# A change to a kernel

A Trainium2 kernel in Tile for eight cores. Each change is traced through the code before it is run; then its result is given, and at the end why.

## The inputs

From the reference program:

~~~python
kernel_name = 'mk_conv_seq_d2_conv_nhwc512_r2_66afb5'
~~~

The reference program's inputs, by name, type and shape, before any split over the cores:

~~~text
x: bfloat16 [2, 32, 32, 256]
L0_conv_gamma: bfloat16 [256]
L0_conv_beta: bfloat16 [256]
L0_conv_wq: bfloat16 [256, 256]
L0_conv_bq: bfloat16 [256]
L0_conv_wk: bfloat16 [256, 256]
L0_conv_bk: bfloat16 [256]
L0_conv_wv: bfloat16 [256, 256]
L0_conv_bv: bfloat16 [256]
L0_conv_wp: bfloat16 [256, 256]
L0_conv_bp: bfloat16 [256]
L1_conv_gn_gamma: bfloat16 [256]
L1_conv_gn_beta: bfloat16 [256]
L1_conv_wq: bfloat16 [256, 256]
L1_conv_bq: bfloat16 [256]
L1_conv_wk: bfloat16 [256, 256]
L1_conv_bk: bfloat16 [256]
L1_conv_wv: bfloat16 [256, 256]
L1_conv_bv: bfloat16 [256]
L1_conv_wo: bfloat16 [256, 256]
L1_conv_bo: bfloat16 [256]
~~~

## The kernel

This version passes the check below.

~~~python
import numpy as np
import concourse.bass as bass
import concourse.tile as tile
from concourse import mybir
from concourse.libnrt import (
    PhysicalAddress,
    get_dma_mask_from_physical,
    logical_to_physical_core_id,
)
from concourse.masks import make_identity
BF = mybir.dt.bfloat16
F32 = mybir.dt.float32
ACTF = mybir.ActivationFunctionType
OP = mybir.AluOpType
ENG = mybir.EngineType
AX = mybir.AxisListType
N = 1024
C = 256
NQ = 256
P = 128
SCALE = 1.0 / 16.0
def input_shard_spec():
    return {"x": ("core_a", None, None, None)}
def _peer(arm, rank):
    phys = logical_to_physical_core_id(
        arm.logical - arm.logical % 8 + rank, arm.node_id_4, trn_type="TRN2"
    )
    pa = PhysicalAddress.from_phys(phys)
    return pa, get_dma_mask_from_physical(arm.pa.phys, phys)
def kernel(tc: tile.TileContext, ins: dict, outs: list) -> None:
    nc = tc.nc
    x = ins["x"].rearrange("b h w c -> (b h w) c")
    out = outs[0].rearrange("b h w c -> (b h w) c")
    W = [
        {k: ins[f"L0_conv_{k}"] for k in ("gamma", "beta", "bq", "bv", "bp", "wq", "wk", "wv", "wp")},
        {
            "gamma": ins["L1_conv_gn_gamma"], "beta": ins["L1_conv_gn_beta"],
            "bq": ins["L1_conv_bq"], "bv": ins["L1_conv_bv"], "bp": ins["L1_conv_bo"],
            "wq": ins["L1_conv_wq"], "wk": ins["L1_conv_wk"], "wv": ins["L1_conv_wv"],
            "wp": ins["L1_conv_wo"],
        },
    ]
    EPS = [1e-5, 1e-6]
    VEC = ("gamma", "beta", "bq", "bv", "bp")
    GA, BE, BQ, BV, BP = range(5)
    with (
        tc.sbuf_pool(name="sb", bufs=1) as sb,
        tc.psum_pool(name="ps", bufs=6) as ps,
        tc.psum_pool(name="pm", bufs=2) as pm,
        tc.manual_schedule(),
    ):
        def pt(name, shape, dtype=F32):
            return ps.tile(list(shape), dtype, name=name, tag="b")
        def mt(name, shape, dtype=F32):
            return pm.tile(list(shape), dtype, name=name, tag="m")
        def mm(o, l, r, start, stop, skip=False):
            nc.tensor.matmul(o, l, r, start=start, stop=stop, skip_group_check=skip)
        def warm(o, n):
            for _ in range(n):
                mm(o, ones[:, 0:P], ones[:, 0:o.shape[-1]], True, True)
        xp = sb.tile([P, 8, C + 4], BF, name="xp")
        xs = xp[:, :, 2:C + 2]
        xr = x.rearrange("(j p) c -> p j c", p=P)
        w = [{k: sb.tile([P, 2, C], BF, name=f"{k}{L}") for k in ("wq", "wk", "wv", "wp")} for L in range(2)]
        vrow = [sb.tile([5, C], BF, name=f"vrow{L}") for L in range(2)]
        ident = sb.tile([P, P], BF, name="ident")
        identf = sb.tile([P, P], F32, name="identf")
        gm = sb.tile([P, P], F32, name="gm_sb")
        gmN = sb.tile([P, P], F32, name="gmN")
        ones = sb.tile([P, 512], BF, name="ones")
        def loadw(eng, L, k):
            eng.dma_start(out=w[L][k][:], in_=W[L][k].rearrange("(h p) d -> p h d", p=P))
        nc.vector.memset(ident[:], 0.0)
        nc.vector.memset(ones[:], 1.0)
        nc.vector.memset(gm[:], 0.125)
        nc.scalar.preload_act_table_set("natural_log_exp_and_others")
        nc.vector.memset(xp[:, :, 1:2], 1.0)
        nc.vector.memset(xp[:, :, C + 2:C + 3], 1.0)
        for q in range(4):
            nc.sync.dma_start(out=xs[:, 2 * q:2 * q + 2, :], in_=xr[:, 2 * q:2 * q + 2, :])
        loadw(nc.sync, 0, "wk")
        loadw(nc.sync, 0, "wq")
        for i in (BV,):
            nc.sync.dma_start(out=vrow[0][i:i + 1, :], in_=W[0][VEC[i]][None, :])
        for k in ("wv", "wp"):
            loadw(nc.sync, 0, k)
        for k in ("wk", "wq", "wv", "wp"):
            loadw(nc.sync, 1, k)
        for i, k in enumerate(VEC):
            nc.sync.dma_start(out=vrow[1][i:i + 1, :], in_=W[1][k][None, :])
        tpid = nc.tensor.partition_id() % 4
        make_identity(nc, ident[:], nomemset=True)
        for i in (GA, BE, BQ, BP):
            nc.gpsimd.dma_start(out=vrow[0][i:i + 1, :], in_=W[0][VEC[i]][None, :])
        gm3 = gm[:].rearrange("p (b i) -> p b i", i=8)
        nc.gpsimd.affine_select(out=gm3, in_=gm3, compare_op=OP.is_ge, fill=0.0, base=0,
                                pattern=[[-8, 16], [0, 8]], channel_multiplier=1)
        nc.gpsimd.affine_select(out=gm3, in_=gm3, compare_op=OP.is_ge, fill=0.0, base=7,
                                pattern=[[8, 16], [0, 8]], channel_multiplier=-1)
        nc.vector.tensor_copy(identf[:], ident[:])
        nc.vector.tensor_scalar(out=gmN[:], in0=gm[:], scalar1=1.0 / N, scalar2=None, op0=OP.mult)
        kT = [sb.tile([P, 2, 2, P], BF, name=f"kT{k}") for k in range(4)]
        vX = [sb.tile([P, 2, C], BF, name=f"vX{k}") for k in range(4)]
        sS = sb.tile([P, 9, 4], F32, name="sS")
        nc.vector.memset(sS[:, 8, 0:4:2], 0.0)
        nc.vector.memset(sS[:, 8, 1:4:2], EPS[1] * N)
        gat = sb.tile([P, 8, 2, C], BF, name="gat")
        own = sb.tile([P, 2, C], BF, name="own")
        wqk = [sb.tile([P, 2, C], BF, name=f"wqk{L}") for L in range(2)]
        wvpa = [sb.tile([P, 2, C], BF, name=f"wvpa{L}") for L in range(2)]
        rq = [sb.tile([P, 2], F32, name=f"rq{L}") for L in range(2)]
        vcol = [sb.tile([P, 2, 5], F32, name=f"vcol{L}") for L in range(2)]
        vcolb = [sb.tile([P, 2, 5], BF, name=f"vcolb{L}") for L in range(2)]
        wkT, wqT, wvT = [None, None], [None, None], [None, None]
        def evac(eng, dst, src):
            if eng is nc.scalar:
                nc.scalar.copy(dst, src)
            else:
                eng.tensor_copy(dst, src)
        def wtrans(L, k):
            p = pt(f"p{k}T{L}", (P, 2, C), BF)
            for dh in range(2):
                for ch in range(2):
                    nc.tensor.transpose(p[:, dh, ch * P:(ch + 1) * P], w[L][k][:, ch, dh * P:(dh + 1) * P], ident[:])
            return p
        def wevac(L, k, p, eng):
            t = sb.tile([P, 2, C], BF, name=f"{k}T{L}")
            evac(eng, t[:], p[:])
            return t
        def wkevac(L, p, eng):
            t = sb.tile([P, 2, C], BF, name=f"wkT{L}")
            if eng is nc.scalar:
                nc.scalar.activation(t[:], p[:], ACTF.Copy, scale=SCALE)
            else:
                eng.tensor_scalar(out=t[:], in0=p[:], scalar1=SCALE, scalar2=None, op0=OP.mult)
            return t
        def rowscale(dst, src, col, eng):
            if eng is nc.scalar:
                nc.scalar.activation(dst, src, ACTF.Identity, scale=col)
            else:
                eng.tensor_scalar(out=dst, in0=src, scalar1=col, scalar2=None, op0=OP.mult)
        def vecs(L, p, start):
            for h in range(2):
                mm(p[:, 5 * h:5 * h + 5], vrow[L][:, h * P:(h + 1) * P], ident[0:5, 0:5], start and h == 0, True, True)
        def vecs2(L, p):
            v = p.rearrange("p (h v) -> p h v", v=5)
            nc.vector.tensor_copy(vcolb[L][:], v)
            nc.vector.tensor_copy(vcol[L][:], v)
        def qb1(L, p):
            for dh in range(2):
                for ch in range(2):
                    mm(p[:, dh:dh + 1], w[L]["wq"][:, ch, dh * P:(dh + 1) * P], vcolb[L][:, ch, BE:BE + 1],
                       False, ch == 1, True)
        def qb2(L, p):
            t = sb.tile([P, 2], BF, name=f"tq{L}")
            nc.vector.tensor_tensor(out=t[:], in0=p, in1=vcol[L][:, :, BQ], op=OP.add)
            return t
        def qb3(L, p, t):
            for ch in range(2):
                for dh in range(2):
                    mm(p[:, ch:ch + 1], wkT[L][:, dh, ch * P:(ch + 1) * P], t[:, dh:dh + 1], False, dh == 1, True)
        def wprod(lT, r, name):
            p = [pt(f"{name}{ch}", (P, C)) for ch in range(2)]
            for ch in range(2):
                for dh in range(2):
                    mm(p[ch][:], lT[:, dh, ch * P:(ch + 1) * P], r[:, dh, :], dh == 0, dh == 1)
            return p
        def wprod1(lT, r, name, alloc=pt):
            p = alloc(name, (P, 2, C))
            for ch in range(2):
                for dh in range(2):
                    mm(p[:, ch, :], lT[:, dh, ch * P:(ch + 1) * P], r[:, dh, :], ch == 0 and dh == 0, dh == 1, True)
            return p
        def xnorm(L, t, xm):
            xn = sb.tile([P, 2, NQ], BF, name=f"xn{L}")
            for h in range(2):
                nc.vector.tensor_scalar(out=xn[:, h, :], in0=xm(h), scalar1=t["mu"][:, h:h + 1],
                                        scalar2=t["rstd"][:, h:h + 1], op0=OP.subtract, op1=OP.mult)
            return xn
        def acols(L, t):
            t["a"] = sb.tile([P, 2], F32, name=f"a{L}")
            t["ra"] = sb.tile([P, 2], F32, name=f"rqa{L}")
            nc.vector.tensor_mul(t["a"][:], t["rstd"][:], vcol[L][:, :, GA])
            nc.vector.tensor_tensor(out=t["ra"][:], in0=rq[L][:], in1=t["a"][:], op=OP.mult)
        def q_mm(L, xn, qt):
            pq = [pt(f"pq{L}{qt}{eh}", (P, P)) for eh in range(2)]
            for eh in (1, 0):
                for h in range(2):
                    mm(pq[eh][:], wqk[L][:, h, eh * P:(eh + 1) * P], xn[:, h, qt * P:(qt + 1) * P], h == 0, h == 1)
            return pq
        def q_ev(L, t, pq, qt):
            qT = sb.tile([P, 2, P], BF, name=f"qT{L}{qt}")
            nc.scalar.activation(qT[:, 1, :], pq[1][:], ACTF.Identity, bias=t["ra"][:, 1:2], scale=t["a"][:, 1:2])
            nc.vector.tensor_scalar(out=qT[:, 0, :], in0=pq[0][:], scalar1=rq[L][:, 0:1],
                                    scalar2=t["a"][:, 0:1], op0=OP.add, op1=OP.mult)
            return qT
        def tvec(L, bb, p):
            for dh in range(2):
                for ch in range(2):
                    mm(p[:, dh:dh + 1], w[L]["wv"][:, ch, dh * P:(dh + 1) * P], bb[:, ch:ch + 1],
                       ch == 0 and dh == 0, ch == 1, True)
            return p
        def tvec2(L, p):
            tv = sb.tile([P, 2], BF, name=f"tv{L}")
            nc.vector.tensor_tensor(out=tv[:], in0=p[:, 0:2], in1=vcol[L][:, :, BV], op=OP.add)
            return tv
        class Att:
            def __init__(s, L, qT, chunks):
                s.L, s.qT, s.chunks = L, qT, chunks
                s.S, s.pPT, s.nmax = {}, {}, [0, 0]
                s.Pm = [sb.tile([P, 8, P], BF, name=f"P{L}{qt}") for qt in range(2)]
                s.PT = [sb.tile([P, 8, P], BF, name=f"PT{L}{qt}") for qt in range(2)]
                s.l = [sb.tile([P, 2], F32, name=f"l{L}{qt}") for qt in range(2)]
                s.nb = [sb.tile([P, 4], F32, name=f"nb{L}{qt}") for qt in range(2)]
            def score(s, qt, g, parts=1):
                t = s.S[qt, g] = pt(f"S{s.L}{qt}{g}", (P, 512))
                first = True
                wd = 512 // parts
                for k in range(parts):
                    for h in range(2):
                        for (c0, cw, rhs) in s.chunks[g]:
                            lo, hi = max(c0, k * wd), min(c0 + cw, (k + 1) * wd)
                            if lo < hi:
                                mm(t[:, lo:hi], s.qT[qt][:, h, :], rhs(h, lo - c0, hi - c0), first, h == 1, True)
                                first = False
            def rowmax(s, qt, g, parts=1):
                wd = 512 // parts
                for k in range(parts):
                    i = s.nmax[qt]
                    s.nmax[qt] += 1
                    nc.vector.reduce_max(s.nb[qt][:, i:i + 1], s.S[qt, g][:, k * wd:(k + 1) * wd], axis=AX.X)
            def halfmax(s, qt, g):
                nc.vector.reduce_max(s.nb[qt][:, g:g + 1], s.S[qt, g][:], axis=AX.X, negate=True)
            def negmax(s, qt):
                nb = s.nb[qt]
                nc.vector.reduce_max(nb[:, 3:4], nb[:, 0:s.nmax[qt]], axis=AX.X, negate=True)
            def exp(s, qt, g):
                nc.scalar.activation(s.Pm[qt][:, 4 * g:4 * g + 4, :], s.S[qt, g][:].rearrange("p (k n) -> p k n", n=P),
                                     ACTF.Exp, bias=s.nb[qt][:, 3:4] if s.L == 0 else s.nb[qt][:, g:g + 1],
                                     accum_out=s.l[qt][:, g:g + 1])
            def trans(s, qt, lo, hi):
                p = s.pPT[qt, lo] = pt(f"pPT{s.L}{qt}{lo}", (P, hi - lo, P), BF)
                for i in range(lo, hi):
                    nc.tensor.transpose(p[:, i - lo, :], s.Pm[qt][:, i, :], ident[:])
            def trans2(s, qt, lo, hi, eng):
                evac(eng, s.PT[qt][:, lo:hi, :], s.pPT[qt, lo][:])
        xT = sb.tile([P, 2, N], BF, name="xT")
        pw = mt("warm0", (P, 512))
        warm(pw[:], 1)
        groups = [list(range(8))]
        shared = [t[:] for t in kT[1:] + vX[1:]] + [sS[:], gat[:]]
        with tc.collective(replica_groups=groups, shared_outs=shared, sems=9) as cc:
            sA, sB, sX = cc.sems[0:3]
            sG = (cc.sems[3:6], cc.sems[6:9])
            gpid = nc.gpsimd.partition_id() % 4
            pG = [pt(f"pG{h}", (P, P + 1)) for h in range(2)]
            def gram(j, h):
                mm(pG[h][:], xs[:, j, h * P:(h + 1) * P], xp[:, j, 1 + h * (P + 1):(h + 1) * (P + 1) + 1], j == 0, j == 7)
            warm(pw[:, 0:P], 1)
            for jp in range(4):
                for h in range(2):
                    for j in (2 * jp, 2 * jp + 1):
                        gram(j, h)
            pk = wtrans(0, "wk")
            pq_ = wtrans(0, "wq")
            mv = sb.tile([P, 2, 2], F32, name="mv")
            jk = sb.tile([P, P], F32, name="jk")
            for h in range(2):
                nc.vector.tensor_tensor_reduce(out=jk[:], in0=pG[h][:, 1 - h:P + 1 - h], in1=identf[:], scale=1.0, scalar=EPS[0] * N,
                                               op0=OP.mult, op1=OP.add, accum_out=mv[:, h, 1:2])
                nc.vector.tensor_copy(mv[:, h, 0:1], pG[h][:, h * P:h * P + 1])
            wkT[0] = wkevac(0, pk, nc.scalar)
            wqT[0] = wevac(0, "wq", pq_, nc.scalar)
            pg0 = mt("pg0", (P, 4))
            mm(pg0[:], gmN[:], mv[:].rearrange("p h s -> p (h s)"), True, True)
            pxo = [pt(f"pxo{h}", (P, 2, P), BF) for h in range(2)]
            for h in range(2):
                for jj in range(2):
                    nc.tensor.transpose(pxo[h][:, jj, :],
                                        xs[:, bass.ds(tpid * 2 + jj, 1), h * P:(h + 1) * P].rearrange("p o c -> p (o c)"),
                                        ident[:])
            n0 = {n: sb.tile([P, 2], F32, name=f"{n}0") for n in ("nv", "lv", "rstd")}
            mu0 = sb.tile([P, 2], F32, name="mu0")
            n0["mu"] = mu0[:]
            for h in range(2):
                nc.vector.tensor_scalar(out=n0["nv"][:, h:h + 1], in0=pg0[:, 2 * h:2 * h + 1],
                                        scalar1=pg0[:, 2 * h:2 * h + 1], scalar2=pg0[:, 2 * h + 1:2 * h + 2],
                                        op0=OP.mult, op1=OP.subtract)
            nc.scalar.activation(n0["lv"][:], n0["nv"][:], ACTF.Ln, scale=-1.0)
            nc.scalar.activation(n0["rstd"][:], n0["lv"][:], ACTF.Exp, scale=-0.5)
            pxT = {}
            def xtrans(g, h, alloc=pt):
                p = pxT[g, h] = alloc(f"pxT{g}{h}", (P, 4, P), BF)
                for i in range(4):
                    nc.tensor.transpose(p[:, i, :], xs[:, 4 * g + i, h * P:(h + 1) * P], ident[:])
            def xtev(g, h, eng):
                evac(eng, xT[:, h, g * 512:(g + 1) * 512], pxT[g, h][:].rearrange("p i n -> p (i n)"))
            xtrans(0, 0)
            nc.vector.tensor_copy(mu0[:], pg0[:, 0:4:2])
            vq0 = mt("vq0", (P, 16))
            vecs(0, vq0[:, 0:10], True)
            vecs2(0, vq0[:, 0:10])
            xtev(0, 0, nc.vector)
            pwqk = wprod(wqT[0], wkT[0], "pwqk0")
            qb1(0, vq0[:, 10:12])
            for h in range(2):
                rowscale(wqk[0][:, h, :], pwqk[h][:], vcol[0][:, h, GA:GA + 1], nc.scalar)
            xn = sb.tile([P, 2, NQ], BF, name="xn0")
            def xn0(h):
                nc.vector.tensor_scalar(out=xn[:, h, :], in0=pxo[h][:].rearrange("p t n -> p (t n)"),
                                        scalar1=mu0[:, h:h + 1], scalar2=n0["rstd"][:, h:h + 1],
                                        op0=OP.subtract, op1=OP.mult)
            xn0(0)
            tq = qb2(0, vq0[:, 10:12])
            xn0(1)
            xtrans(0, 1)
            xtrans(1, 0)
            qb3(0, vq0[:, 12:14], tq)
            n0["a"] = sb.tile([P, 2], F32, name="a0")
            n0["ra"] = sb.tile([P, 2], F32, name="rqa0")
            ma0 = sb.tile([P, 2], F32, name="ma0")
            bb0 = sb.tile([P, 2], BF, name="bb0")
            nc.vector.tensor_mul(n0["a"][:], n0["rstd"][:], vcol[0][:, :, GA])
            nc.vector.tensor_copy(rq[0][:], vq0[:, 12:14])
            nc.vector.tensor_tensor(out=ma0[:], in0=n0["mu"], in1=n0["a"][:], op=OP.mult)
            nc.vector.tensor_tensor(out=n0["ra"][:], in0=rq[0][:], in1=n0["a"][:], op=OP.mult)
            xtev(0, 1, nc.scalar)
            pqs = [q_mm(0, xn, qt) for qt in range(2)]
            xtrans(1, 1, mt)
            qT0 = [None, None]
            qT0[0] = q_ev(0, n0, pqs[0], 0)
            xtev(1, 0, nc.scalar)
            xtev(1, 1, nc.vector)
            qT0[1] = q_ev(0, n0, pqs[1], 1)
            nc.vector.tensor_tensor(out=bb0[:], in0=vcol[0][:, :, BE], in1=ma0[:], op=OP.subtract)
            xoT = sb.tile([P, 2, NQ], BF, name="xoT")
            nc.gpsimd.tensor_copy(xoT[:], xT[:, :, bass.ds(gpid * NQ, NQ)])
            A = Att(0, qT0, [[(0, 512, (lambda h, lo, hi, g=g: xT[:, h, g * 512 + lo:g * 512 + hi]))] for g in range(2)])
            A.score(0, 0, 2)
            A.rowmax(0, 0)
            A.score(0, 1)
            p = wtrans(0, "wv")
            wvT[0] = wevac(0, "wv", p, nc.scalar)
            A.score(1, 0)
            A.rowmax(0, 1)
            A.negmax(0)
            A.score(1, 1)
            A.exp(0, 0)
            A.rowmax(1, 0)
            A.rowmax(1, 1)
            A.exp(0, 1)
            A.negmax(1)
            A.exp(1, 0)
            A.exp(1, 1)
            pwv = wprod1(wvT[0], w[0]["wp"], "pwvp0", mt)
            for h in range(2):
                rowscale(wvpa[0][:, h, :], pwv[:, h, :], n0["a"][:, h:h + 1], nc.scalar)
            ptc0 = mt("ptc0", (P, 4))
            ptv0 = tvec(0, bb0, ptc0)
            zT0 = sb.tile([P, 2, 2, P], BF, name="zT0")
            po, rlb = [None] * 2, [None] * 2
            sq = sb.tile([P, P], BF, name="sq")
            sqv = sb.tile([P, P], BF, name="sqv")
            pxt = {}
            def pv_0(qt, lo, hi):
                if lo == 0:
                    po[qt] = pt(f"po0{qt}", (P, 2, P))
                for kt in range(lo, hi):
                    for h in range(2):
                        mm(po[qt][:, h, :], xs[:, kt, h * P:(h + 1) * P], A.PT[qt][:, kt, :],
                           kt == 0 and h == 0, kt == 7, True)
            rl0 = [sb.tile([P, 1], F32, name=f"rl0{qt}") for qt in range(2)]
            dg = [sb.tile([P, P], BF, name=f"dg{qt}") for qt in range(2)]
            def rl_recip(qt):
                ls = sb.tile([P, 1], F32, name=f"ls0{qt}")
                nc.vector.tensor_tensor(out=ls[:], in0=A.l[qt][:, 0:1], in1=A.l[qt][:, 1:2], op=OP.add)
                nc.vector.reciprocal(rl0[qt][:], ls[:])
            def rl_diag(qt):
                nc.vector.tensor_scalar(out=dg[qt][:], in0=ident[:], scalar1=rl0[qt][:], scalar2=None, op0=OP.mult)
            def rl_bcast(qt):
                prl = pt(f"prl{qt}", (P, P))
                mm(prl[:], ones[:, 0:P], dg[qt][:], True, True)
                rlb[qt] = sb.tile([P, P], F32, name=f"rlb{qt}")
                nc.scalar.copy(rlb[qt][:], prl[:])
            def z0(qt):
                nc.vector.tensor_tensor(out=zT0[:, qt, :, :], in0=po[qt][:],
                                        in1=rlb[qt][:, None, :].to_broadcast([P, 2, P]), op=OP.mult)
            def keys(qt):
                for eh in (1, 0):
                    pxt[qt, eh] = pt(f"pxt{qt}{eh}", (P, P))
                mm(pxt[qt, 1][:], ident[:], xoT[:, 1, qt * P:(qt + 1) * P], True, False)
                for eh in (1, 0):
                    for h in range(2):
                        mm(pxt[qt, eh][:], wvpa[0][:, h, eh * P:(eh + 1) * P], zT0[:, qt, h, :],
                           eh == 0 and h == 0, h == 1)
            def keys2(qt):
                k = kT[0][:, qt, :, :]
                nc.scalar.activation(k[:, 1, :], pxt[qt, 1][:], ACTF.Identity, bias=cc0[:, 1:2],
                                     accum_out=sS[:, qt, 2:3])
                nc.vector.scalar_tensor_tensor(out=k[:, 0, :], in0=pxt[qt, 0][:], scalar=cc0[:, 0:1],
                                               in1=xoT[:, 0, qt * P:(qt + 1) * P],
                                               op0=OP.add, op1=OP.add, accum_out=sS[:, qt, 0:1])
                nc.scalar.activation(sq[:], pxt[qt, 1][:], ACTF.Square, bias=cc0[:, 1:2], accum_out=sS[:, qt, 3:4])
                nc.vector.tensor_tensor_reduce(out=sqv[:], in0=k[:, 0, :], in1=k[:, 0, :], scale=1.0, scalar=0.0,
                                               op0=OP.mult, op1=OP.add, accum_out=sS[:, qt, 1:2])
            A.trans(0, 0, 4)
            A.trans2(0, 0, 4, nc.vector)
            tv0 = tvec2(0, ptv0)
            A.trans(0, 4, 8)
            A.trans2(0, 4, 8, nc.vector)
            for eh in range(2):
                for dh in range(2):
                    mm(ptc0[:, 2 + eh:3 + eh], w[0]["wp"][:, dh, eh * P:(eh + 1) * P], tv0[:, dh:dh + 1], False, dh == 1, True)
            pv_0(0, 0, 4)
            rl_recip(0)
            rl_diag(0)
            A.trans(1, 0, 4)
            A.trans2(1, 0, 4, nc.vector)
            pv_0(0, 4, 6)
            cc0 = sb.tile([P, 2], F32, name="cc0")
            rl_recip(1)
            A.trans(1, 4, 8)
            A.trans2(1, 4, 8, nc.vector)
            rl_diag(1)
            pv_0(0, 6, 8)
            rl_bcast(0)
            pv_0(1, 0, 4)
            nc.vector.tensor_tensor(out=cc0[:], in0=ptc0[:, 2:4], in1=vcol[0][:, :, BP], op=OP.add)
            z0(0)
            pv_0(1, 4, 6)
            rl_bcast(1)
            pv_0(1, 6, 8)
            keys(0)
            z0(1)
            keys2(0)
            keys(1)
            keys2(1)
            pk = wtrans(1, "wk")
            pq_ = wtrans(1, "wq")
            wkT[1] = wkevac(1, pk, nc.scalar)
            wqT[1] = wevac(1, "wq", pq_, nc.vector)
            pm1 = mt("pm1", (P, 16))
            vecs(1, pm1[:, 0:10], True)
            pwvT = wtrans(1, "wv")
            vecs2(1, pm1[:, 0:10])
            wvT[1] = wevac(1, "wv", pwvT, nc.vector)
            px1 = pt("px1", (P, 2, C), BF)
            for qt in range(2):
                for h in range(2):
                    nc.tensor.transpose(px1[:, qt, h * P:(h + 1) * P], kT[0][:, qt, h, :], ident[:])
            x1n = sb.tile([P, 2, C], BF, name="x1n")
            evac(nc.vector, x1n[:], px1[:])
            qb1(1, pm1[:, 10:12])
            tq = qb2(1, pm1[:, 10:12])
            def xfer(m, src, dst, pa, sem):
                return bass.RemoteDMATransfer(dma_engine_mask=m, src=src,
                                              dst=bass.Dst(dst, rid=pa.rid, pnc=pa.pnc, write_sem=sem.sem))
            def send(arm, src, dsts, sems):
                for k, sub in ((2, 0x00FF), (3, 0xFF00), (1, 0xFFFF)):
                    pa, mask = _peer(arm, (arm.logical % 8) ^ k)
                    assert mask & sub == sub
                    cc.remote_dma_fused([xfer(sub, src, dsts(k), pa, sems(k))])
            for arm in tc.SwitchCoreId([ENG.Pool], n=128):
                send(arm, sS[:, 0:2, :], lambda k: sS[:, 2 * k:2 * k + 2, :], lambda k: sB)
                send(arm, kT[0][:], lambda k: kT[k][:], lambda k: sA)
            cc.wait_inc(sB, 32, acquire=[sS[:, 2:8, :]])
            pg1 = mt("pg1", (P, 36))
            mm(pg1[:], gmN[:], sS[:].rearrange("p k s -> p (k s)"), True, True)
            pwqk = wprod1(wqT[1], wkT[1], "pwqk1")
            qb3(1, pm1[:, 12:14], tq)
            pwvp1 = wprod(wvT[1], w[1]["wp"], "pwvp1")
            warm(mt("warm4", (P, 512))[:], 2)
            pgs1 = sb.tile([P, 4], F32, name="pgs1")
            nc.vector.reduce_sum(pgs1[:], pg1[:].rearrange("p (k s) -> p s k", s=4), axis=AX.X)
            n1 = {n: sb.tile([P, 2], F32, name=f"{n}1") for n in ("m2", "nv", "lv", "rstd")}
            n1["mu"] = pgs1[:, 0:4:2]
            nc.vector.tensor_tensor(out=n1["m2"][:], in0=n1["mu"], in1=n1["mu"], op=OP.mult)
            nc.vector.tensor_tensor(out=n1["nv"][:], in0=pgs1[:, 1:4:2], in1=n1["m2"][:], op=OP.subtract)
            nc.scalar.activation(n1["lv"][:], n1["nv"][:], ACTF.Ln)
            nc.scalar.activation(n1["rstd"][:], n1["lv"][:], ACTF.Exp, scale=-0.5)
            rowscale(wqk[1][:, 0, :], pwqk[:, 0, :], vcol[1][:, 0, GA:GA + 1], nc.scalar)
            rowscale(wqk[1][:, 1, :], pwqk[:, 1, :], vcol[1][:, 1, GA:GA + 1], nc.scalar)
            nc.vector.tensor_copy(rq[1][:], pm1[:, 12:14])
            n1["a"] = sb.tile([P, 2], F32, name="a1")
            nc.vector.tensor_mul(n1["a"][:], n1["rstd"][:], vcol[1][:, :, GA])
            xn = xnorm(1, n1, lambda h: kT[0][:, :, h, :])
            n1["ra"] = sb.tile([P, 2], F32, name="rqa1")
            nc.vector.tensor_tensor(out=n1["ra"][:], in0=rq[1][:], in1=n1["a"][:], op=OP.mult)
            ma1 = sb.tile([P, 2], F32, name="ma1")
            bb1 = sb.tile([P, 2], BF, name="bb1")
            nc.vector.tensor_tensor(out=ma1[:], in0=n1["mu"], in1=n1["a"][:], op=OP.mult)
            for h, eng in enumerate((nc.scalar, nc.vector)):
                rowscale(wvpa[1][:, h, :], pwvp1[h][:], n1["a"][:, h:h + 1], eng)
            nc.vector.tensor_tensor(out=bb1[:], in0=vcol[1][:, :, BE], in1=ma1[:], op=OP.subtract)
            pqs = [q_mm(1, xn, qt) for qt in range(2)]
            qT1 = [q_ev(1, n1, pqs[qt], qt) for qt in range(2)]
            pvx = [None, None]
            def vown(qt):
                pvx[qt] = pt(f"pvx{qt}", (P, C))
                for h in range(2):
                    mm(pvx[qt][:], kT[0][:, qt, h, :], wvpa[1][:, h, :], h == 0, h == 1)
                nc.scalar.copy(vX[0][:, qt, :], pvx[qt][:])
            vown(0)
            ptv1 = tvec(1, bb1, mt("ptv1", (P, 2)))
            tv1 = tvec2(1, ptv1)
            vown(1)
            for arm in tc.SwitchCoreId([ENG.Pool], n=128):
                for qt in range(2):
                    send(arm, vX[0][:, qt, :], lambda k: vX[k][:, qt, :], lambda k: sX)
            cc.wait_inc(sA, 32, acquire=[kT[k][:] for k in range(1, 4)])
            A = Att(1, qT1,
                    [[(i * NQ, NQ, (lambda h, lo, hi, k=2 * g + i: kT[k][:, lo // P:hi // P, h, :])) for i in range(2)]
                     for g in range(2)])
            A.score(0, 0, 2)
            A.halfmax(0, 0)
            A.score(0, 1)
            A.halfmax(0, 1)
            A.score(1, 0)
            A.exp(0, 0)
            A.halfmax(1, 0)
            A.score(1, 1)
            pcr1 = mt("pcr1", (P, C))
            mm(pcr1[:], tv1[:, 0:1].to_broadcast([P, P]), w[1]["wp"][:, 0, :], True, False)
            for h in range(2):
                mm(pcr1[:, h * P:(h + 1) * P], vcolb[1][:, h, BP:BP + 1].to_broadcast([P, P]), ident[:], False, False, True)
            mm(pcr1[:], tv1[:, 1:2].to_broadcast([P, P]), w[1]["wp"][:, 1, :], False, True)
            cr1 = sb.tile([P, C], F32, name="cr1")
            A.exp(0, 1)
            nc.scalar.copy(cr1[:], pcr1[:])
            r1 = sb.tile([P, 2, C], F32, name="r1")
            for t in range(2):
                nc.gpsimd.tensor_tensor(out=r1[:, t, :], in0=x1n[:, t, :], in1=cr1[:], op=OP.add)
            f1 = [sb.tile([P, 2], F32, name=f"f1{qt}") for qt in range(2)]
            nm1 = sb.tile([P, 2], F32, name="nm1")
            g1 = [sb.tile([P, 2], F32, name=f"g1{qt}") for qt in range(2)]
            lj = sb.tile([P, 2], F32, name="lj")
            ls1 = sb.tile([P, 2], F32, name="ls1")
            rl1 = sb.tile([P, 2], F32, name="rl1")
            def fac0(qt):
                nc.vector.tensor_tensor(out=nm1[:, qt:qt + 1], in0=A.nb[qt][:, 0:1], in1=A.nb[qt][:, 1:2], op=OP.min)
            def fac1(qt):
                nc.scalar.activation(f1[qt][:], A.nb[qt][:, 0:2], ACTF.Exp, bias=nm1[:, qt:qt + 1], scale=-1.0)
            def fac2(qt):
                nc.vector.tensor_tensor_reduce(out=lj[:], in0=f1[qt][:], in1=A.l[qt][:, 0:2], scale=1.0, scalar=0.0,
                                               op0=OP.mult, op1=OP.add, accum_out=ls1[:, qt:qt + 1])
            def fac3(qt):
                nc.vector.reciprocal(rl1[:, qt:qt + 1], ls1[:, qt:qt + 1])
            def fac4(qt, eng):
                eng.tensor_scalar(out=g1[qt][:], in0=f1[qt][:], scalar1=rl1[:, qt:qt + 1], scalar2=None, op0=OP.mult)
            fac0(0)
            A.halfmax(1, 1)
            fac1(0)
            A.exp(1, 0)
            fac0(1)
            fac2(0)
            A.exp(1, 1)
            fac1(1)
            cc.wait_inc(sX, 64, acquire=[vX[k][:] for k in range(1, 4)])
            po1 = {}
            tA = [sb.tile([P, C], F32, name=f"tA{qt}") for qt in range(2)]
            def pv_1(qt, g, lo=0, hi=4):
                if lo == 0:
                    po1[qt, g] = pt(f"po1{qt}{g}", (P, C))
                for i in range(lo, hi):
                    kt = 4 * g + i
                    mm(po1[qt, g][:], A.PT[qt][:, kt, :], vX[kt // 2][:, kt % 2, :], i == 0, i == 3)
            def part(qt):
                nc.vector.scalar_tensor_tensor(out=tA[qt][:], in0=po1[qt, 0][:], scalar=g1[qt][:, 0:1], in1=r1[:, qt, :],
                                               op0=OP.mult, op1=OP.add)
            def final(qt):
                nc.vector.scalar_tensor_tensor(out=own[:, qt, :], in0=po1[qt, 1][:], scalar=g1[qt][:, 1:2], in1=tA[qt][:],
                                               op0=OP.mult, op1=OP.add)
            A.trans(0, 0, 4)
            A.trans2(0, 0, 4, nc.vector)
            fac3(0)
            A.trans(0, 4, 8)
            A.trans2(0, 4, 8, nc.vector)
            fac4(0, nc.vector)
            pv_1(0, 0)
            part(0)
            A.trans(1, 0, 4)
            A.trans2(1, 0, 4, nc.vector)
            pv_1(0, 1, 0, 2)
            A.trans(1, 4, 8)
            A.trans2(1, 4, 8, nc.scalar)
            fac2(1)
            fac3(1)
            fac4(1, nc.gpsimd)
            pv_1(0, 1, 2, 4)
            final(0)
            pv_1(1, 0)
            part(1)
            pv_1(1, 1)
            final(1)
            outr = out.rearrange("(r t p) e -> p t r e", r=8, p=P)
            parts = (((1, 2), (2, 6), (6, 8)), ((1, 4), (4, 6), (6, 8)))
            for arm in tc.SwitchCoreId([ENG.Pool, ENG.SP, ENG.Activation], n=128):
                rank = arm.logical % 8
                if rank == 0:
                    def store(eng, qt, i):
                        lo, hi = parts[qt][i]
                        n = sum(16 if r < 4 else 8 for r in range(lo, hi))
                        cc.wait_inc(sG[qt][i], n, acquire=[gat[:, lo:hi, qt, :]])
                        eng.dma_start(out=outr[:, qt, lo:hi, :], in_=gat[:, lo:hi, qt, :])
                    nc.sync.dma_start(out=outr[:, 0, 0, :], in_=own[:, 0, :])
                    store(nc.sync, 0, 0)
                    nc.sync.dma_start(out=outr[:, 1, 0, :], in_=own[:, 1, :])
                    store(nc.scalar, 0, 1)
                    store(nc.sync, 0, 2)
                    store(nc.scalar, 1, 0)
                    store(nc.sync, 1, 1)
                    store(nc.scalar, 1, 2)
                else:
                    pa, mask = _peer(arm, 0)
                    for qt in range(2):
                        i = [j for j, (lo, hi) in enumerate(parts[qt]) if lo <= rank < hi][0]
                        cc.remote_dma_fused([xfer(mask, own[:, qt, :], gat[:, rank, qt, :], pa, sG[qt][i])])
~~~

## The check

Each version is built for the chip and then run in the instruction-level simulator with its race detector on. The run must end, and the outputs must be finite and agree with the reference within bounds. A version can fail by a data race, a semaphore race, a deadlock, NaN or inf, wrong values, a read of memory that it has not written, or a refusal by the build. The simulator fills memory that was never written with NaN and refuses most reads of bytes that still belong to an earlier tile. Tile gives a tile its slot at its first write; tiles of one tag take their slots in the order in which the code first writes them, while other ready work may be reordered; a deadlock over slots is found when the kernel is built.

## Change 1, to the kernel above

~~~diff
--- before.py
+++ after.py
@@ -451,7 +451,12 @@
             x1n = sb.tile([P, 2, C], BF, name="x1n")
             evac(nc.vector, x1n[:], px1[:])
             qb1(1, pm1[:, 10:12])
+            for dh in range(2):
+                for ch in range(2):
+                    mm(pm1[:, 14 + dh:15 + dh], w[1]["wv"][:, ch, dh * P:(dh + 1) * P], vcolb[1][:, ch, BE:BE + 1],
+                       False, ch == 1, True)
             tq = qb2(1, pm1[:, 10:12])
+            tv1 = tvec2(1, pm1[:, 14:16])
             def xfer(m, src, dst, pa, sem):
                 return bass.RemoteDMATransfer(dma_engine_mask=m, src=src,
                                               dst=bass.Dst(dst, rid=pa.rid, pnc=pa.pnc, write_sem=sem.sem))
@@ -463,13 +468,24 @@
             for arm in tc.SwitchCoreId([ENG.Pool], n=128):
                 send(arm, sS[:, 0:2, :], lambda k: sS[:, 2 * k:2 * k + 2, :], lambda k: sB)
                 send(arm, kT[0][:], lambda k: kT[k][:], lambda k: sA)
+            pwqk = [pt(f"pwqk1{ch}", (P, C)) for ch in range(2)]
+            for dh in range(2):
+                mm(pwqk[0][:], wqT[1][:, dh, 0:P], wkT[1][:, dh, :], dh == 0, dh == 1)
             cc.wait_inc(sB, 32, acquire=[sS[:, 2:8, :]])
             pg1 = mt("pg1", (P, 36))
             mm(pg1[:], gmN[:], sS[:].rearrange("p k s -> p (k s)"), True, True)
-            pwqk = wprod1(wqT[1], wkT[1], "pwqk1")
+            for dh in range(2):
+                mm(pwqk[1][:], wqT[1][:, dh, P:C], wkT[1][:, dh, :], dh == 0, dh == 1)
             qb3(1, pm1[:, 12:14], tq)
             pwvp1 = wprod(wvT[1], w[1]["wp"], "pwvp1")
-            warm(mt("warm4", (P, 512))[:], 2)
+            for h in range(2):
+                rowscale(wqk[1][:, h, :], pwqk[h][:], vcol[1][:, h, GA:GA + 1], nc.scalar)
+            pcr1 = mt("pcr1", (P, C))
+            warm(pcr1[:], 3)
+            mm(pcr1[:], tv1[:, 0:1].to_broadcast([P, P]), w[1]["wp"][:, 0, :], True, False)
+            for h in range(2):
+                mm(pcr1[:, h * P:(h + 1) * P], vcolb[1][:, h, BP:BP + 1].to_broadcast([P, P]), ident[:], False, False, True)
+            mm(pcr1[:], tv1[:, 1:2].to_broadcast([P, P]), w[1]["wp"][:, 1, :], False, True)
             pgs1 = sb.tile([P, 4], F32, name="pgs1")
             nc.vector.reduce_sum(pgs1[:], pg1[:].rearrange("p (k s) -> p s k", s=4), axis=AX.X)
             n1 = {n: sb.tile([P, 2], F32, name=f"{n}1") for n in ("m2", "nv", "lv", "rstd")}
@@ -478,35 +494,32 @@
             nc.vector.tensor_tensor(out=n1["nv"][:], in0=pgs1[:, 1:4:2], in1=n1["m2"][:], op=OP.subtract)
             nc.scalar.activation(n1["lv"][:], n1["nv"][:], ACTF.Ln)
             nc.scalar.activation(n1["rstd"][:], n1["lv"][:], ACTF.Exp, scale=-0.5)
-            rowscale(wqk[1][:, 0, :], pwqk[:, 0, :], vcol[1][:, 0, GA:GA + 1], nc.scalar)
-            rowscale(wqk[1][:, 1, :], pwqk[:, 1, :], vcol[1][:, 1, GA:GA + 1], nc.scalar)
+            for h in range(2):
+                rowscale(wvpa[1][:, h, :], pwvp1[h][:], vcol[1][:, h, GA:GA + 1], nc.scalar)
+            cr1 = sb.tile([P, C], F32, name="cr1")
+            nc.scalar.copy(cr1[:], pcr1[:])
+            r1 = sb.tile([P, 2, C], F32, name="r1")
+            nc.gpsimd.tensor_tensor(out=r1[:, 0, :], in0=x1n[:, 0, :], in1=cr1[:], op=OP.add)
             nc.vector.tensor_copy(rq[1][:], pm1[:, 12:14])
             n1["a"] = sb.tile([P, 2], F32, name="a1")
             nc.vector.tensor_mul(n1["a"][:], n1["rstd"][:], vcol[1][:, :, GA])
             xn = xnorm(1, n1, lambda h: kT[0][:, :, h, :])
             n1["ra"] = sb.tile([P, 2], F32, name="rqa1")
             nc.vector.tensor_tensor(out=n1["ra"][:], in0=rq[1][:], in1=n1["a"][:], op=OP.mult)
-            ma1 = sb.tile([P, 2], F32, name="ma1")
-            bb1 = sb.tile([P, 2], BF, name="bb1")
-            nc.vector.tensor_tensor(out=ma1[:], in0=n1["mu"], in1=n1["a"][:], op=OP.mult)
-            for h, eng in enumerate((nc.scalar, nc.vector)):
-                rowscale(wvpa[1][:, h, :], pwvp1[h][:], n1["a"][:, h:h + 1], eng)
-            nc.vector.tensor_tensor(out=bb1[:], in0=vcol[1][:, :, BE], in1=ma1[:], op=OP.subtract)
             pqs = [q_mm(1, xn, qt) for qt in range(2)]
             qT1 = [q_ev(1, n1, pqs[qt], qt) for qt in range(2)]
             pvx = [None, None]
             def vown(qt):
                 pvx[qt] = pt(f"pvx{qt}", (P, C))
                 for h in range(2):
-                    mm(pvx[qt][:], kT[0][:, qt, h, :], wvpa[1][:, h, :], h == 0, h == 1)
-                nc.scalar.copy(vX[0][:, qt, :], pvx[qt][:])
+                    mm(pvx[qt][:], xn[:, h, qt * P:(qt + 1) * P], wvpa[1][:, h, :], h == 0, h == 1)
+                evac(nc.vector if qt else nc.scalar, vX[0][:, qt, :], pvx[qt][:])
             vown(0)
-            ptv1 = tvec(1, bb1, mt("ptv1", (P, 2)))
-            tv1 = tvec2(1, ptv1)
             vown(1)
             for arm in tc.SwitchCoreId([ENG.Pool], n=128):
                 for qt in range(2):
                     send(arm, vX[0][:, qt, :], lambda k: vX[k][:, qt, :], lambda k: sX)
+            nc.gpsimd.tensor_tensor(out=r1[:, 1, :], in0=x1n[:, 1, :], in1=cr1[:], op=OP.add)
             cc.wait_inc(sA, 32, acquire=[kT[k][:] for k in range(1, 4)])
             A = Att(1, qT1,
                     [[(i * NQ, NQ, (lambda h, lo, hi, k=2 * g + i: kT[k][:, lo // P:hi // P, h, :])) for i in range(2)]
@@ -519,17 +532,7 @@
             A.exp(0, 0)
             A.halfmax(1, 0)
             A.score(1, 1)
-            pcr1 = mt("pcr1", (P, C))
-            mm(pcr1[:], tv1[:, 0:1].to_broadcast([P, P]), w[1]["wp"][:, 0, :], True, False)
-            for h in range(2):
-                mm(pcr1[:, h * P:(h + 1) * P], vcolb[1][:, h, BP:BP + 1].to_broadcast([P, P]), ident[:], False, False, True)
-            mm(pcr1[:], tv1[:, 1:2].to_broadcast([P, P]), w[1]["wp"][:, 1, :], False, True)
-            cr1 = sb.tile([P, C], F32, name="cr1")
             A.exp(0, 1)
-            nc.scalar.copy(cr1[:], pcr1[:])
-            r1 = sb.tile([P, 2, C], F32, name="r1")
-            for t in range(2):
-                nc.gpsimd.tensor_tensor(out=r1[:, t, :], in0=x1n[:, t, :], in1=cr1[:], op=OP.add)
             f1 = [sb.tile([P, 2], F32, name=f"f1{qt}") for qt in range(2)]
             nm1 = sb.tile([P, 2], F32, name="nm1")
             g1 = [sb.tile([P, 2], F32, name=f"g1{qt}") for qt in range(2)]
@@ -551,10 +554,7 @@
             A.halfmax(1, 1)
             fac1(0)
             A.exp(1, 0)
-            fac0(1)
-            fac2(0)
             A.exp(1, 1)
-            fac1(1)
             cc.wait_inc(sX, 64, acquire=[vX[k][:] for k in range(1, 4)])
             po1 = {}
             tA = [sb.tile([P, C], F32, name=f"tA{qt}") for qt in range(2)]
@@ -571,15 +571,18 @@
                 nc.vector.scalar_tensor_tensor(out=own[:, qt, :], in0=po1[qt, 1][:], scalar=g1[qt][:, 1:2], in1=tA[qt][:],
                                                op0=OP.mult, op1=OP.add)
             A.trans(0, 0, 4)
+            fac2(0)
             A.trans2(0, 0, 4, nc.vector)
+            fac0(1)
+            fac1(1)
             fac3(0)
             A.trans(0, 4, 8)
             A.trans2(0, 4, 8, nc.vector)
             fac4(0, nc.vector)
             pv_1(0, 0)
-            part(0)
             A.trans(1, 0, 4)
             A.trans2(1, 0, 4, nc.vector)
+            part(0)
             pv_1(0, 1, 0, 2)
             A.trans(1, 4, 8)
             A.trans2(1, 4, 8, nc.scalar)
~~~

### Trace

1. The hunks in order.
 - (a) Four matmuls write `pm1[:, 14:16]`; `tv1 = tvec2(1, pm1[:, 14:16])` moves up.
 - (b) `pwqk` becomes two tag "b" tiles, `pwqk10` and `pwqk11`; the first is computed before the `sB` wait. The `wqk[1]` rowscales move up. `warm4` goes; `pcr1` (tag "m") takes its place with 3 warm matmuls and then the real group.
 - (c) `wvpa[1]` is scaled by gamma alone on `nc.scalar`. `cr1` and `r1[:, 0, :]` move up. `ma1`, `bb1` and `ptv1` go. `vown` multiplies `xn`, with the second evacuation on `nc.vector`. `r1[:, 1, :]` comes after the `vX` send.
 - (d) The old `pcr1`/`cr1`/`r1` block goes.
 - (e) `fac0(1)`, `fac2(0)` and `fac1(1)` move into the transpose section; `part(0)` comes after `trans2(1, 0, 4)`.

2. Do columns 14:16 of `pm1` start clean? `pm1` is (P, 16), so 14 and 15 are in range. `vecs(1, pm1[:, 0:10], True)` has start only at h=0, which clears the written bits of the whole 2 KiB bank over all four quadrants. Afterwards h=1 writes 5:10 and `qb1` writes 10:12. For dh=0, ch=0 goes to column 14 with start False: the bit is clear, so it overwrites and sets. ch=1 adds. dh=1 does the same in column 15. The Trainium skill's PSUM page gives this as a legal idiom: one clearing matmul in the bank, later groups on disjoint columns. `qb3` still takes 12:14, which nobody else writes. Closed by the single start in `vecs`.

3. The operands of those matmuls: `w[1]["wv"][:, ch, dh*128:...]` is 128x128 bf16 from a load; `vcolb[1][:, ch, BE:BE+1]` is 128x1, written by `vecs2(1, ...)` above. `tvec2` reads `p[:, 0:2]`, which is 14:16, plus `vcol[1][:, :, BV]`: one PSUM input and one SBUF input on VectorE. Its tile is named `tv1`, once only. All legal.

4. Is the algebra the same? Formerly v was x·(a∘Wvp), and the constant carried (beta − mu·a)·Wv + bv, with a = rstd·gamma. Now v is xn·(gamma∘Wvp) with xn = (x − mu)·rstd, and the constant is beta·Wv + bv. Summed with softmax weights that total 1, the two agree. Every core sends the new form and uses the shared statistics, so the remote `vX[k]` are consistent. `xn[:, h, qt*128:(qt+1)*128]` has channels on partitions and 128 tokens, the same orientation as `kT[0][:, qt, h, :]`. `xn` is written by `xnorm` before `vown`, and the scores still take raw `kT`. `n1["a"]` remains for `q_ev` and is still produced. Values hold.

5. The split `pwqk`: `wqT[1][:, dh, 0:P]` and `[P:C]` are what `lT[:, dh, ch*P:(ch+1)*P]` gives for ch 0 and 1; start is dh==0 in each own bank. Both rowscales read `pwqk[h][:]`, (128, 256), into `wqk[1][:, h, :]`. The names differ from layer 0's `pwqk00`/`pwqk01`.

6. Tag "m", two slots. First writes run `ptc0`, `pm1`, `pg1`, `pcr1`. When `warm(pcr1[:], 3)` comes, `pm1` and `pg1` may both be held. Can it block forever? `pm1` is freed after `qb3` (earlier on PE) and the `rq[1]` copy on VectorE; `pg1` after `reduce_sum`. VectorE's path to the `rq` copy is `reduce_sum`, `m2`, `nv`, copy. These need only `pg1` and `qb3`, both ahead of the warm matmuls on PE. No ScalarE result stands in that path. No cycle, whichever slot is granted. The removed `warm4` made the same demand; `ptv1` is gone, and nothing later asks for the tag.

7. Does ScalarE close a loop? Its order is the `wqk` rowscales, `lv`, `rstd`, the `wvpa` rowscales, the `cr1` copy, then `q_ev`. `lv` needs `nv`; `cr1` needs `pcr1`, which needs step 6's VectorE work, then `tv1` and `vcolb`, both early. `q_mm` on PE comes after `pcr1` and needs `xn`, hence `rstd`, which precedes `cr1`. Acyclic.

8. Contents of `pcr1`: the warm matmuls write 256 columns of ones products, each with start; the first real matmul starts again over (P, 256), clearing the bits and overwriting. The bias halves and the second `tv1` term accumulate. The warm data does not survive.

9. Tag "b", six slots: `pwqk10`, `pwqk11`, `pwvp10`, `pwvp11`, then four `pq` tiles, `pvx0`, `pvx1`. The earlier `pkT1`, `pqT1`, `pwvT1` and `px1` are evacuated by instructions already ahead of the sends. The products take four slots and `pq` of qt=0 two more; qt=1 needs the `pwqk` slots, freed by the early rowscales. `pvx` needs `wvpa`, whose rowscales free `pwvp`. No allocation waits on an instruction behind it.

10. Pool order is `sS` and `kT` sends, `r1[:, 0]`, `vX` sends, `r1[:, 1]`. `r1[:, 0]` waits for `cr1` and `x1n`, which need no `vX` from a peer; `sX` therefore still reaches 64 on every core. GpSimd reads only SBUF here. The code executing `wait_inc` is not printed, but its counts and acquired buffers are unchanged.

11. `vown(1)` goes through `evac(nc.vector, ...)`: PSUM f32 to SBUF bf16 in `vX[0][:, 1, :]`, disjoint from half 0. The send for qt=1 reads it, and Tile tracks that edge.

12. The factor chain: `fac0(0)` and `fac1(0)` stay early. `fac2(0)` writes `ls1[:, 0]` before `fac3(0)`, then `fac4(0)`. `fac0(1)` precedes `fac1(1)`, after `halfmax(1, 1)`; `fac2(1)` comes later still. Does ScalarE's `fac1(1)` wait on something behind itself? It waits on VectorE past `trans2(0, 0, 4)`, hence on PE's `trans(0, 0, 4)`, which needs `exp(0, 0)`, earlier on ScalarE. PE's `trans(1, ...)` needs exps also earlier. Ordered.

13. With `part(0)` late, tag "b" holds `pPT00`, `pPT04`, `po100`, `pPT10`, `po101`, `pPT14`: six. `po110` needs one slot more, and `trans2(0, 0, 4)` frees one. `part(0)` itself needs only `po100`, `g1[0]` and `r1[:, 0]`, all earlier, and `final(0)` follows it.

14. Weighing: no fault was found. The riskiest new access is the `pcr1` slot taken while `pm1` and `pg1` are live, closed by the VectorE chain from `reduce_sum` to `nc.vector.tensor_copy(rq[1][:], pm1[:, 12:14])`, which waits on nothing behind the warm matmuls. The next is `pm1[:, 14:16]`, closed by the one start in `vecs`. The forecast is a pass.

Verdict before the run: it passes the check (chance of passing: 90 in 100).

### Result

The version passed the check.

## Why change 1 passed

A near version read memory that it had not written, or went out of bounds:

~~~text
concourse.bass_interp.WorkerFailure: Worker process crashed during simulation: 1 (exit code 1), 2 (exit code 1), 3 (exit code 1), 4 (exit code 1), 5 (exit code 1), 6 (exit code 1), 7 (exit code 1)
Worker 1 raised RuntimeError: Attempt to read data for sbuf tensor nm1_2187 (id: 111) accessed memory that's uninitialized
(The other workers' errors are in this exception's `raised`, and on stderr.)
~~~

From that version to this one:

~~~diff
--- before.py
+++ after.py
@@ -556,5 +556,4 @@
             A.exp(1, 0)
             A.exp(1, 1)
-            fac1(1)
             cc.wait_inc(sX, 64, acquire=[vX[k][:] for k in range(1, 4)])
             po1 = {}
@@ -576,4 +575,5 @@
             A.trans2(0, 0, 4, nc.vector)
             fac0(1)
+            fac1(1)
             fac3(0)
             A.trans(0, 4, 8)
~~~

The version holds because `fac0(1)` stands before `fac1(1)`. `fac0(1)` is the only code that writes column 1 of `nm1`: `out=nm1[:, qt:qt + 1]` with qt=1. `fac1(1)` reads it as `bias=nm1[:, qt:qt + 1]`. Its inputs come earlier still: `A.halfmax(1, 0)` and `A.halfmax(1, 1)` fill columns 0 and 1 of `A.nb[1]`, the two that `fac0(1)` reads. `fac2(1)`, which reads `f1[1]`, follows.

In the near version `fac1(1)` stood right after `A.exp(1, 1)`, while `fac0(1)` already stood after `A.trans2(0, 0, 4, nc.vector)`. The read came before its writer in the code. Tile's dependency tracking then has no earlier write of that column to order the read after, only a later write. The message says `nm1_2187` was read while uninitialized, which fits. It does not name the column; column 1 is likely, since `fac0(0)` had written column 0 before `fac1(0)`.

The rule comes from the check: memory that was never written is refused on a read such as this one, of an activation's `bias`. The two hunks remove the early call and put it after its writer. The move closes no cycle: `fac1(1)` waits on VectorE past `A.trans2(0, 0, 4, nc.vector)`, and the exps needed there stand earlier on ScalarE.

On a chip. No chip run of this version is shown, and a pass in the simulator leaves that open.

The trace in hindsight. Step 12 decided it: "`fac0(1)` precedes `fac1(1)`, after `halfmax(1, 1)`" is exactly the order that the near version lacked. Step 14 ranked the `pcr1` slot and `pm1[:, 14:16]` as riskier, and no run shown failed there.

Steps 9 and 13 give some tile names wrongly: by the code's name strings `pkT1` and `pqT1` are `pwkT1` and `pwqT1`, and `pPT00`, `pPT04`, `pPT10` and `pPT14` are `pPT100`, `pPT104`, `pPT110` and `pPT114`. Their slot counts and conclusions stand.

Step 10 rested on code that is not printed, the code behind `wait_inc`. Step 11 took the edge from the `vX` copy to the send as tracked without a printed line. The result settles, for the simulator, the doubts over slots, send order and values.

To carry over. When calls that share a small column buffer are moved one by one, check for each column that its writer still stands before its reader in the code; here that is `fac0(1)` before `fac1(1)` on `nm1`.
